# A change to a kernel

A Trainium2 kernel in raw Bass. Each change is traced through the code before it is run; then its result is given, and at the end why.

## The inputs

The reference program's inputs, by name, type and shape:

~~~text
L0_attn_a_x: float32 [4, 1024, 128]
L0_attn_a_w_wave: float32 [128, 24]
L0_attn_a_b_wave: float32 [24]
L0_attn_a_w_query: float32 [128, 128]
L0_attn_a_b_query: float32 [128]
L0_attn_a_key_weight: float32 [16]
L0_attn_a_w_se1: float32 [128, 32]
L0_attn_a_b_se1: float32 [32]
L0_attn_a_w_se2: float32 [32, 128]
L0_attn_a_b_se2: float32 [128]
L0_attn_a_w_out: float32 [128, 128]
L0_attn_b_W_in: float32 [128, 512]
L0_attn_b_W_A: float32 [256, 16]
L0_attn_b_W_B: float32 [256, 16]
L0_attn_b_W_C: float32 [256, 16]
L0_attn_b_W_out: float32 [256, 128]
L0_attn_b_norm_w: float32 [256]
L0_ffn_ln1_g: float32 [128]
L0_ffn_ln1_b: float32 [128]
L0_ffn_w_qkv: float32 [128, 384]
L0_ffn_b_qkv: float32 [384]
L0_ffn_w_o: float32 [128, 128]
L0_ffn_b_o: float32 [128]
L0_ffn_ln2_g: float32 [128]
L0_ffn_ln2_b: float32 [128]
L0_ffn_gate_w: float32 [128, 8]
L0_ffn_gate_b: float32 [8]
L0_ffn_W1: float32 [8, 128, 512]
L0_ffn_b1: float32 [8, 512]
L0_ffn_W2: float32 [8, 512, 128]
L0_ffn_b2: float32 [8, 128]
L1_attn_a_norm_w: float32 [128]
L1_attn_a_skip_w: float32 [256, 128]
L1_attn_a_in_w: float32 [256, 128]
L1_attn_a_conv_w: float32 [256, 4]
L1_attn_a_conv_b: float32 [256]
L1_attn_a_wd1: float32 [64, 256]
L1_attn_a_wd2: float32 [256, 64]
L1_attn_a_wd2_b: float32 [256]
L1_attn_a_wb: float32 [16, 256]
L1_attn_a_wc: float32 [16, 256]
L1_attn_a_A_log: float32 [256, 16]
L1_attn_a_W_D: float32 [256]
L1_attn_a_out_w: float32 [128, 256]
L1_attn_b_norm_w: float32 [128]
L1_attn_b_norm_b: float32 [128]
L1_attn_b_in_w: float32 [512, 128]
L1_attn_b_in_b: float32 [512]
L1_attn_b_conv_w: float32 [256, 1, 4]
L1_attn_b_conv_b: float32 [256]
L1_attn_b_xproj_w: float32 [33, 256]
L1_attn_b_A_log: float32 [16]
L1_attn_b_D: float32 [256]
L1_attn_b_out_w: float32 [128, 256]
L1_attn_b_out_b: float32 [128]
L1_ffn_gate_w: float32 [128, 8]
L1_ffn_gate_b: float32 [8]
L1_ffn_sw1: float32 [1, 128, 256]
L1_ffn_sb1: float32 [1, 256]
L1_ffn_sw2: float32 [1, 128, 128]
L1_ffn_sb2: float32 [1, 128]
L1_ffn_rw1: float32 [8, 128, 256]
L1_ffn_rb1: float32 [8, 256]
L1_ffn_rw2: float32 [8, 128, 128]
L1_ffn_rb2: float32 [8, 128]
L2_attn_a_attention_mask: int32 [4, 256]
L2_attn_a_ln_attn_g: float32 [128]
L2_attn_a_ln_attn_b: float32 [128]
L2_attn_a_Wq: float32 [128, 128]
L2_attn_a_bq: float32 [128]
L2_attn_a_Wk: float32 [128, 128]
L2_attn_a_bk: float32 [128]
L2_attn_a_Wv: float32 [128, 128]
L2_attn_a_bv: float32 [128]
L2_attn_a_ln_conv_g: float32 [128]
L2_attn_a_ln_conv_b: float32 [128]
L2_attn_a_conv_w: float32 [128, 32, 4]
L2_attn_a_conv_b: float32 [128]
L2_attn_a_ln_boom_g: float32 [128]
L2_attn_a_ln_boom_b: float32 [128]
L2_attn_a_Wb: float32 [512, 128]
L2_attn_a_bb: float32 [512]
L2_attn_a_Wu: float32 [128, 512]
L2_attn_a_bu: float32 [128]
L2_attn_b_W_qkv: float32 [384, 128]
L2_attn_b_b_qkv: float32 [384]
L2_attn_b_W_out: float32 [128, 128]
L2_attn_b_b_out: float32 [128]
L2_ffn_router_weight: float32 [16, 128]
L2_ffn_e_bias: float32 [16]
L2_ffn_gate_w: float32 [16, 64, 128]
L2_ffn_up_w: float32 [16, 64, 128]
L2_ffn_down_w: float32 [16, 128, 64]
L2_ffn_sh_gate_w: float32 [128, 128]
L2_ffn_sh_up_w: float32 [128, 128]
L2_ffn_sh_down_w: float32 [128, 128]
L3_attn_a_g_ln: float32 [128]
L3_attn_a_Wq: float32 [128, 128]
L3_attn_a_Wkv: float32 [128, 256]
L3_attn_a_Wo: float32 [128, 128]
L3_attn_b_Wq: float32 [128, 128]
L3_attn_b_Wk: float32 [128, 128]
L3_attn_b_Wv: float32 [128, 128]
L3_attn_b_Wo: float32 [128, 128]
L3_attn_b_Wg: float32 [16, 128]
L3_attn_b_bg: float32 [16]
L3_ffn_Wr: float32 [128, 32]
L3_ffn_br: float32 [32]
L3_ffn_Wg_s: float32 [128, 64]
L3_ffn_bg_s: float32 [64]
L3_ffn_Wu_s: float32 [128, 64]
L3_ffn_bu_s: float32 [64]
L3_ffn_Wd_s: float32 [64, 128]
L3_ffn_bd_s: float32 [128]
L3_ffn_Wg: float32 [32, 128, 64]
L3_ffn_bg: float32 [32, 64]
L3_ffn_Wu: float32 [32, 128, 64]
L3_ffn_bu: float32 [32, 64]
L3_ffn_Wd: float32 [32, 64, 128]
L3_ffn_bd: float32 [32, 128]
~~~

## The kernel

This version passes the check below. Parts that the changes do not touch are left out, as marked.

~~~python
from collections import namedtuple
from contextlib import ExitStack
import concourse.bass as bass
from concourse import mybir
F32 = mybir.dt.float32
BF16 = mybir.dt.bfloat16
I32 = mybir.dt.int32
U32 = mybir.dt.uint32
ALU = mybir.AluOpType
ACT = mybir.ActivationFunctionType
AX = mybir.AxisListType
BATCH, SEQ, C = 4, 1024, 128
TOKENS = BATCH * SEQ
TB = 512
NTB = TOKENS // TB
def semaphores(nc, stage, names):
    return namedtuple("Semaphores", names)(*(nc.alloc_semaphore(f"{stage}_{n}") for n in names.split()))
def release(nc, sems):
    nc.clear_and_free_semaphores(list(sems))
    nc.all_engine_barrier()
# ... lines 21 to 26 left out
        def sb(n, shape):
            return ctx.enter_context(nc.sbuf_tensor(f"{name}_{n}", shape, F32))
# ... lines 29 to 31 left out
        ident = sb("ident", [128, 128])
# ... lines 33 to 39 left out
        block = ctx.enter_context(nc.Block())
# ... lines 41 to 43 left out
        def _(sp):
            for n, vector in enumerate((gain, shift)):
                if vector is not None:
                    with nc.allow_non_contiguous_dma("one value per partition"):
                        sp.dma_start(par[:, n, :], vector.rearrange("(t p) -> p t", p=128)).then_inc(s.params, 16)
        @block.gpsimd
        def _(pool):
            pool.memset(average[:], 1.0 / (128 * nt)).then_inc(s.consts, 1)
            pool.memset(eps_col[:], eps).then_inc(s.consts, 1)
            pool.memset(ident[:], 0.0).then_inc(s.consts, 1)
            pool.wait_ge(s.consts, 3)
            pool.affine_select(out=ident[:], in_=ident[:], compare_op=ALU.not_equal, fill=1.0, base=0,
                               pattern=[[-1, 128]], channel_multiplier=1).then_inc(s.consts, 1)
# ... lines 57 to 150 left out
    NT = len(tiles)
# ... lines 152 to 155 left out
        def sb(n, shape, dt=F32):
            return ctx.enter_context(nc.sbuf_tensor(f"{name}_{n}", shape, dt))
# ... lines 158 to 174 left out
        ident_bf = sb("ident_bf", [128, 128], BF16)
        hb = sb("hb", [128, TB])
# ... lines 177 to 199 left out
        loads = []
# ... lines 201 to 216 left out
        block = ctx.enter_context(nc.Block())
        @block.sync
        def _(sp):
            if has_down_bias:
                sp.wait_ge(s.cleared, 1)
            with nc.allow_non_contiguous_dma("parameters, one value per partition"):
                for to, source in loads:
                    sp.dma_start(to, source).then_inc(s.loads, 16)
# ... lines 225 to 517 left out
PARTS = 3
STACK = PARTS * PARTS * DH
MAXROW = 96
# ... lines 521 to 524 left out
        def sb(n, shape, dt=F32):
            return ctx.enter_context(nc.sbuf_tensor(f"{name}_{n}", shape, dt))
# ... lines 527 to 532 left out
        hb = sb("hb", [128, TB])
# ... lines 534 to 538 left out
        written = (s.written0, s.written1)
        loads = [(wqk[:, 0, :], w["wq"]), (wqk[:, 1, :], w["wk"]), (wv[:], w["wv"])]
# ... lines 541 to 547 left out
        block = ctx.enter_context(nc.Block())
# ... lines 549 to 572 left out
        def _(pool):
            pool.memset(v_all[:, :, :, DH:DH + 1], 1.0).then_inc(s.ones, 1)
            pool.sem_inc(s.rest_ready, 1)
            with pool.Fori(0, BATCH) as b:
                for j in range(2):
                    k = b * 2 + j
                    pool.wait_ge(s.part1, k + 2)
                    pool.wait_ge(s.part3, k + 1)
                    nc.gpsimd.tensor_tensor(rest[:], full[:], part[0][:, j], ALU.subtract).then_inc(s.rest_ready, 1)
# ... lines 582 to 655 left out
def attention(nc, name, scratch, v_all, target, w):
# ... lines 657 to 659 left out
    with ExitStack() as ctx:
        def sb(n, shape, dt=F32):
            return ctx.enter_context(nc.sbuf_tensor(f"{name}_{n}", shape, dt))
# ... lines 663 to 665 left out
        max_ps = ps("max_ps", [128, 2, TB])
        o_ps = ps("o_ps", [128, TB])
        y_ps = ps("y_ps", [128, TB])
        qs = sb("qs", [128, 2, 4, SEQ], BF16)
# ... lines 670 to 676 left out
        nparts = sb("nparts", [128, 16, PARTS], BF16)
# ... lines 678 to 680 left out
        ident = sb("ident", [128, 128])
        ident_bf = sb("ident_bf", [128, 128], BF16)
        zero_bf = sb("zero_bf", [128, TB], BF16)
        o_sb = sb("o_sb", [128, TB])
        inv = sb("inv", [128, 16])
        inv_rows = sb("inv_rows", [128, TB])
# ... lines 687 to 693 stand in the diff
        LOADS = 16 * (16 + bias)
        STACKS = 16 * 4 * 6
# ... lines 696 to 698 left out
            return [(j, half * 4 + q, kh) for j in range(4) for q in range(4) for kh in range(2)
                    if not (causal and kh == 1 and half == 0)]
# ... lines 701 to 706 stand in the diff
        block = ctx.enter_context(nc.Block())
        @block.sync
        def _(sp):
# ... lines 710 to 718 left out
            sp.sem_inc(s.stack_used, 2)
            with sp.Fori(0, GROUPS // 2) as i:
                for z in range(2):
                    sp.wait_ge(s.stack_used, i * 2 + z + 1)
# ... lines 723 to 732 left out
        def _(pool):
# ... lines 734 to 746 left out
            pool.affine_select(out=total[:], in_=total[:], compare_op=ALU.not_equal, fill=1.0, base=-DH,
                               pattern=[[-32, 4]], channel_multiplier=1).then_inc(s.consts, 1)
            pool.affine_select(out=ident[:], in_=ident[:], compare_op=ALU.not_equal, fill=1.0, base=0,
                               pattern=[[-1, 128]], channel_multiplier=1).then_inc(s.consts, 1)
            pool.affine_select(out=ident_bf[:], in_=ident_bf[:], compare_op=ALU.not_equal, fill=1.0, base=0,
                               pattern=[[-1, 128]], channel_multiplier=1).then_inc(s.consts, 1)
            if causal:
                pool.affine_select(out=mask_k[:], in_=mask_k[:], compare_op=ALU.is_ge, fill=NEG, base=-384,
                                   pattern=[[1, 896]], channel_multiplier=-1).then_inc(s.consts, 1)
                pool.affine_select(out=mask_q[:], in_=mask_q[:], compare_op=ALU.is_ge, fill=NEG, base=384,
                                   pattern=[[-1, 896]], channel_multiplier=1).then_inc(s.consts, 1)
# ... lines 758 to 761 left out
            def expand(i, z):
                for half in range(2):
                    it = (i * 2 + z) * 2 + half
# ... lines 765 to 780 left out
        def _(pe):
            pe.wait_ge(s.consts, CONSTS)
            pe.wait_ge(s.ones, 1)
# ... lines 784 to 786 left out
            def maximum(G, z, half, n):
                j, q, kh = maxima(half)[n]
                k = n + (len(maxima(0)) if half else 0)
                pe.wait_ge(s.mx_read, G * NM + k + 1)
                out = max_ps[:, n % 2, :]
                diagonal = causal and kh == q // 4
                if diagonal:
                    off = (q % 4) * 128
                    nc.tensor.matmul(out, ident_bf[:], mask_q[:, 384 - off:896 - off], start=True, stop=False)
# ... lines 796 to 810 stand in the diff
                k = n + (len(units(0)) if half else 0)
                if e == 0:
                    pe.wait_ge(s.prob_ready, G * NU + k + 1)
# ... lines 814 to 824 left out
            def values(G, z, half, n, e):
                j, p = units(half)[n]
                k = n + (len(units(0)) if half else 0)
                if e == 0:
                    pe.wait_ge(s.prob_ready, G * NU + k + 3)
                if n == 0:
                    pe.wait_ge(s.o_copied, G * 2 + half + 1)
# ... lines 832 to 837 left out
            def sums(it):
                pe.wait_ge(s.o_copied, it + 2)
                pe.wait_ge(s.y_read, it + 1)
# ... lines 841 to 844 left out
            def spread(it):
                pe.wait_ge(s.inv_rows_ready, it + 1)
# ... lines 847 to 851 left out
            def project(it, g):
                pe.wait_ge(s.on_ready, it + 2)
                nc.tensor.matmul(y_ps[:], wo[:, g, :], on[:], start=True, stop=True).then_inc(s.y, 1)
            def operands(b, g):
                pe.wait_ge(stacks[g % 2], (b * 2 + g // 2 + 1) * STACKS)
                pe.wait_ge(s.vg_ready, b * 4 + g + 3)
            def half_step(b, g, half, first, last):
                G, z = b * 4 + g, g % 2
                it = G * 2 + half
# ... lines 861 to 872 stand in the diff
                        maximum(next_G, next_z, next_half, done)
                        done += 1
                    scores(G, z, half, n, 1)
                    for e in range(2):
                        if done < todo:
                            maximum(next_G, next_z, next_half, done)
# ... lines 879 to 881 left out
                    while done < todo:
                        maximum(next_G, next_z, next_half, done)
                        done += 1
                    if n == SUMS_AT and not first:
                        sums(it - 1)
                    if n == SPREAD_AT and not first:
# ... lines 888 to 902 stand in the diff
            with pe.Fori(1, BATCH - 1) as b:
# ... lines 904 to 909 left out
            sums(GROUPS * 2 - 1)
            spread(GROUPS * 2 - 1)
# ... lines 912 to 925 stand in the diff
                for n in range(nu):
                    act.wait_ge(s.sc, base + n + 1)
# ... lines 928 to 942 stand in the diff
                        half_step(i * 2 + z, z, half, last=False)
            for z in range(2):
                for half in range(2):
                    half_step(GROUPS - 2 + z, z, half, last=z == 1 and half == 1)
        @block.vector
        def _(dve):
            dve.sem_inc(s.mx_read, 2)
# ... lines 950 to 954 left out
            V.memset(ks[MAXROW:MAXROW + PARTS], 1.0).then_inc(s.ones, 1)
            def maximum(G, half, n):
                j, q, kh = maxima(half)[n]
                k = G * NM + n + (len(maxima(0)) if half else 0)
# ... lines 959 to 965 stand in the diff
                V.tensor_reduce(nmax[:], hs, AX.X, ALU.max, negate=True).then_inc(s.chain, 1)
                dve.wait_ge(s.chain, it * 5 + 1)
                V.tensor_copy(nparts[:, :, 0], nmax[:]).then_inc(s.chain, 1)
                dve.wait_ge(s.chain, it * 5 + 2)
                V.tensor_tensor(nrest[:], nmax[:], nparts[:, :, 0], ALU.subtract).then_inc(s.chain, 1)
                dve.wait_ge(s.chain, it * 5 + 3)
# ... lines 972 to 977 stand in the diff
            def weigh(it):
                dve.wait_ge(s.spread, it + 1)
                V.tensor_tensor(on[:], o_sb[:], y_ps[:], ALU.mult).then_inc(s.on_ready, 1)
            def add_output(b, g, half):
                it = (b * 4 + g) * 2 + half
                dve.wait_ge(s.y, it + 1)
# ... lines 984 to 995 left out
            def half_step(b, g, half, first, last):
                G = b * 4 + g
                it = G * 2 + half
                done = 0
                for n in range(len(units(half))):
# ... lines 1001 to 1005 left out
                    if n == SPREAD_AT and not first:
                        weigh(it - 1)
                    if n == PROJECT_AT and not first:
# ... lines 1009 to 1011 left out
                            add_output(b, g - 1, 1)
# ... lines 1013 to 1022 stand in the diff
            with dve.Fori(1, BATCH - 1) as b:
# ... lines 1024 to 1033 left out
def project(nc, name, src, outs):
    n_out, nk = len(outs), len(src)
    add = outs[0].get("add", False)
    slots = 4 if n_out % 2 == 0 else 2
    with ExitStack() as ctx:
        def sb(n, shape):
            return ctx.enter_context(nc.sbuf_tensor(f"{name}_{n}", shape, F32))
        out_ps = ctx.enter_context(nc.psum_tensor(f"{name}_ps", [128, slots, TB], F32))
        weights = sb("weights", [128, n_out, nk, 128])
        bias = sb("bias", [128, n_out])
        s = semaphores(nc, name, "loads product taken")
        loads = []
# ... lines 1046 to 1052 left out
        block = ctx.enter_context(nc.Block())
        @block.sync
        def _(sp):
            with nc.allow_non_contiguous_dma("biases, one value per partition"):
                for to, source in loads:
                    sp.dma_start(to, source).then_inc(s.loads, 16)
        @block.tensor
        def _(pe):
            pe.wait_ge(s.loads, 16 * len(loads))
            with pe.Fori(0, BATCH) as b:
                for j in range(2):
                    tok = bass.ds(b * SEQ + j * TB, TB)
# ... lines 1065 to 1070 left out
                            mm = nc.tensor.matmul(out_ps[0:o["rows"], m % slots, :],
                                                  weights[0:kr, n, k, 0:o["rows"]], src[k][0:kr, tok],
                                                  start=(k == 0), stop=(k == nk - 1))
                        mm.then_inc(s.product, 1)
        def take(engine, compute):
            engine.sem_inc(s.taken, slots)
            engine.wait_ge(s.loads, 16 * len(loads))
            with engine.Fori(0, BATCH) as b:
                for j in range(2):
                    tok = bass.ds(b * SEQ + j * TB, TB)
# ... lines 1081 to 1088 left out
            def _(dve):
                def compute(n, o, dst, ps):
                    if o.get("bias") is None:
                        return nc.vector.tensor_tensor(dst, dst, ps, ALU.add)
                    return nc.vector.scalar_tensor_tensor(out=dst, in0=ps, scalar=bias[0:o["rows"], n:n + 1],
                                                          in1=dst, op0=ALU.add, op1=ALU.add)
                take(dve, compute)
        else:
            @block.scalar
            def _(act):
                def compute(n, o, dst, ps):
                    return nc.scalar.activation(
                        dst, ps, o.get("func", ACT.Identity),
                        bias=bias[0:o["rows"], n:n + 1] if o.get("bias") is not None else 0.0)
                take(act, compute)
    release(nc, s)
def causal_conv(nc, name, tiles, weight, shift):
    nt, taps = len(tiles), 4
    with ExitStack() as ctx:
        def sb(n, shape):
            return ctx.enter_context(nc.sbuf_tensor(f"{name}_{n}", shape, F32))
        wt = sb("wt", [128, nt, taps])
        bt = sb("bt", [128, nt])
        acc = sb("acc", [128, 2, SEQ])
        s = semaphores(nc, name, "loads first chain summed done")
        block = ctx.enter_context(nc.Block())
        @block.sync
        def _(sp):
            with nc.allow_non_contiguous_dma("taps, one row per partition"):
                sp.dma_start(wt[:], weight.rearrange("(t p) k -> p t k", p=128)).then_inc(s.loads, 16)
                sp.dma_start(bt[:], shift.rearrange("(t p) -> p t", p=128)).then_inc(s.loads, 16)
# ... lines 1120 to 1151 left out
        scalars, loads = {}, []
# ... lines 1153 to 1156 left out
        block = ctx.enter_context(nc.Block())
        @block.sync
        def _(sp):
            with nc.allow_non_contiguous_dma("one value per partition"):
                for to, source in loads:
                    sp.dma_start(to, source).then_inc(s.loads, 16)
# ... lines 1163 to 1178 left out
def grouped_conv(nc, name, h, target, weight, shift):
    with ExitStack() as ctx:
        def sb(n, shape):
            return ctx.enter_context(nc.sbuf_tensor(f"{name}_{n}", shape, F32))
        ps = ctx.enter_context(nc.psum_tensor(f"{name}_ps", [128, 2, TB], F32))
# ... lines 1184 to 1186 left out
        block = ctx.enter_context(nc.Block())
        @block.sync
        def _(sp):
            sp.wait_ge(s.zeroed, 1)
            with nc.allow_non_contiguous_dma("blocks of 32"):
                for g in range(4):
                    r = slice(32 * g, 32 * g + 32)
                    sp.dma_start(wt[r, :, r], weight[:, :, r].rearrange("k i o -> i k o")).then_inc(s.loads, 16)
                sp.dma_start(bt[:], column(shift)).then_inc(s.loads, 16)
        @block.gpsimd
        def _(pool):
            pool.memset(wt[:], 0.0).then_inc(s.zeroed, 1)
# ... lines 1199 to 1211 left out
        def _(dve):
            dve.sem_inc(s.taken, 2)
            dve.wait_ge(s.loads, 80)
            with dve.Fori(0, BATCH) as b:
                for j in range(2):
                    tok = bass.ds(b * SEQ + j * TB, TB)
                    dve.wait_ge(s.product, b * 2 + j + 1)
                    nc.vector.scalar_tensor_tensor(out=target[:, tok], in0=ps[:, j, :], scalar=bt[:],
                                                   in1=target[:, tok], op0=ALU.add, op1=ALU.add).then_inc(s.taken, 1)
# ... lines 1221 to 1223 left out
        def sb(n, shape, dt=F32):
            return ctx.enter_context(nc.sbuf_tensor(f"{name}_{n}", shape, dt))
# ... lines 1226 to 1230 left out
        block = ctx.enter_context(nc.Block())
        @block.gpsimd
        def _(pool):
            pool.iota(count[:], pattern=[[1, SEQ]], base=1, channel_multiplier=0).then_inc(s.consts, 1)
            pool.memset(one[:], 1.0).then_inc(s.consts, 1)
# ... lines 1236 to 1260 left out
        def sb(n, shape):
            return ctx.enter_context(nc.sbuf_tensor(f"{name}_{n}", shape, F32))
# ... lines 1263 to 1268 left out
        block = ctx.enter_context(nc.Block())
        @block.sync
        def _(sp):
            sp.dma_start(wc[:], w_c.rearrange("(t p) n -> p t n", p=128)).then_inc(s.loads, 16)
        @block.gpsimd
        def _(pool):
            pool.memset(mean[:], 1.0 / 16).then_inc(s.consts, 1)
# ... lines 1276 to 1303 left out
def selective_scan(nc, name, u, b_rows, c_rows, y, delta=None, a_log=None, decay_rows=None):
    N, NT = 16, 2
# ... lines 1306 to 1310 left out
        def sb(n, shape, dt=F32):
            return ctx.enter_context(nc.sbuf_tensor(f"{name}_{n}", shape, dt))
        row_ps = ctx.enter_context(nc.psum_tensor(f"{name}_row_ps", [128, 2, 2, TB], F32))
        y_ps = ctx.enter_context(nc.psum_tensor(f"{name}_y_ps", [128, NT, 2, TB], F32))
        ident = sb("ident", [128, 128])
# ... lines 1316 to 1330 left out
        block = ctx.enter_context(nc.Block())
# ... lines 1332 to 1493 left out
        block = ctx.enter_context(nc.Block())
# ... lines 1495 to 1510 left out
        def _(dve):
            with dve.Fori(0, BATCH) as b:
                for t in range(nt):
                    tok = bass.ds(b * SEQ, SEQ)
                    dve.wait_ge(s.a_step, b * (3 * nt) + 3 * t + 3)
                    nc.vector.scalar_tensor_tensor(out=tiles[t][:, tok], in0=tiles[t][:, tok], scalar=0.0,
                                                   in1=a[:, t % 2], op0=ALU.max, op1=ALU.add).then_inc(s.done, 1)
# ... lines 1518 to 1522 left out
        def _(dve):
            with dve.Fori(0, BATCH) as b:
                r = rows[:, bass.ds(b * SEQ, SEQ)]
                nc.vector.tensor_scalar(r, r, -5.0, 0.0, ALU.max, ALU.min).then_inc(s.clipped, 1)
# ... lines 1527 to 1541 left out
        block = ctx.enter_context(nc.Block())
# ... lines 1543 to 1558 left out
        def _(act):
            with act.Fori(0, BATCH) as b:
                for z in range(2):
                    act.wait_ge(s.low_ready, b * 4 + z + 1)
                    nc.scalar.activation(low[:, z], low[:, z], ACT.Exp).then_inc(s.expd, 1)
    release(nc, s)
def gated_linear_attention(nc, name, q, k, v, gate, y):
    NT = 8
    with ExitStack() as ctx:
        def sb(n, shape):
            return ctx.enter_context(nc.sbuf_tensor(f"{name}_{n}", shape, F32))
# ... lines 1570 to 1582 left out
        block = ctx.enter_context(nc.Block())
        @block.gpsimd
        def _(pool):
# ... lines 1586 to 1600 left out
            pool.affine_select(out=sel_g[:], in_=sel_g[:], compare_op=ALU.is_ge, fill=0.0, base=63,
                               pattern=[[-128, NT], [-1, 128]], channel_multiplier=64).then_inc(s.consts, 1)
            n = 8
            for h in range(2):
                part = sel_j[:, :, 64 * h:64 * h + 64].rearrange("p t (i j) -> p t i j", i=8)
                pool.affine_select(out=part, in_=part, compare_op=ALU.not_equal, fill=1.0, base=-8 * h,
                                   pattern=[[-16, NT], [0, 8], [-1, 8]], channel_multiplier=1).then_inc(s.consts, 1)
                n += 1
                pool.wait_ge(s.consts, n)
            for i in range(8):
                for t in range(NT):
                    part = sum_j[:, t, 16 * t:16 * t + 16].rearrange("p (h j) -> p h j", h=2)
                    pool.affine_select(out=part, in_=part, compare_op=ALU.not_equal, fill=1.0, base=-8 * i,
                                       pattern=[[-64, 2], [-1, 8]], channel_multiplier=1).then_inc(s.consts, 1)
# ... lines 1615 to 1670 left out
        def _(dve):
# ... lines 1672 to 1674 left out
            dve.sem_inc(s.summed, 2)
            with dve.Fori(0, BATCH) as b:
                for t in range(NT):
# ... lines 1678 to 1690 left out
                    dve.wait_ge(s.summed, g + 1)
                    nc.vector.tensor_tensor(qst[:, t % 2], st[:], rep_ps[:, 0].rearrange("p j t -> p (j t)"),
                                            ALU.mult).then_inc(s.qs_ready, 1)
# ... lines 1694 to 1714 stand in the diff
        avg = sb("avg", [128, 3, SUBS])
        qk = sb("qk", [128, SUBS, H])
        pos, cell, mask, rel, env, t33 = (sb(m, [128, SUBS, S]) for m in ("pos", "cell", "mask", "rel", "env", "t33"))
        cell_i = sb("cell_i", [128, SUBS, S], I32)
        sc = sb("sc", [128, SUBS * H, S])
        first = sb("first", [128, 1])
# ... lines 1721 to 1728 stand in the diff
        block = ctx.enter_context(nc.Block())
        @block.sync
# ... lines 1731 to 1742 stand in the diff
            pool.iota(grid_i[:], pattern=[[1, S]], base=-(S // 2), channel_multiplier=0).then_inc(s.consts, 1)
            pool.iota(centre_i[:], pattern=[[128, SUBS]], base=0, channel_multiplier=1).then_inc(s.consts, 1)
# ... lines 1745 to 1772 stand in the diff
                act.wait_ge(s.wave_silu, b + 1)
                w = wave[:].rearrange("p q (f h) -> p f q h", f=3)
                nc.scalar.activation(wave_f[:, 0], w[:, 0], ACT.Sigmoid)
                nc.scalar.activation(wave_f[:, 2], w[:, 2], ACT.Sigmoid)
                nc.scalar.activation(wave_f[:, 1], w[:, 1], ACT.Tanh).then_inc(s.wave_done, 1)
                act.wait_ge(s.env_in, b + 1)
# ... lines 1779 to 1784 stand in the diff
            dve.sem_inc(s.done, 1)
            dve.wait_ge(s.loads, 16 * len(loads))
            dve.wait_ge(s.consts, 4)
            V.tensor_copy(grid[:], grid_i[:]).then_inc(s.setup, 1)
            V.tensor_copy(centre[:], centre_i[:]).then_inc(s.setup, 1)
            dve.wait_ge(s.setup, 2)
            V.scalar_tensor_tensor(out=grid_abs[:], in0=grid[:], scalar=-1.0, in1=grid[:], op0=ALU.mult,
                                   op1=ALU.max).then_inc(s.setup, 1)
            V.memset(first[:], 0.0).then_inc(s.setup, 1)
# ... lines 1794 to 1800 stand in the diff
                    def link(ins):
                        links[0] += 1
                        ins.then_inc(s.chain, 1)
                        dve.wait_ge(s.chain, k * LINKS + links[0])
                    def over_samples(a):
                        return a.unsqueeze(2).to_broadcast([128, SUBS, S])
                    def over_tiles(a, n=S):
                        return a.unsqueeze(1).to_broadcast([128, SUBS, n])
                    dve.wait_ge(s.products, k + 1)
                    link(tt(wave[:], wave_ps[:], over_tiles(b_wave[:], WH), ALU.add))
                    tt(query[:], query_ps[:], over_tiles(b_query[:], H * POS), ALU.add).then_inc(s.query_in, 1)
                    dve.wait_ge(s.query_silu, k + 1)
# ... lines 1813 to 1816 left out
                    dve.wait_ge(s.wave_done, k + 1)
# ... lines 1818 to 1853 left out
                    tt(sc[:], sc[:], wide(big[:]), ALU.subtract).then_inc(s.exp_in, 1)
                    dve.wait_ge(s.exp_done, k + 1)
                    dve.wait_ge(s.env_done, k + 1)
# ... lines 1857 to 1860 left out
                    for q in range(SUBS):
                        last = tt(sc[:, q * H:(q + 1) * H, :], sc[:, q * H:(q + 1) * H, :],
                                  env[:, q].unsqueeze(1).to_broadcast([128, H, S]), ALU.mult)
                    link(last)
                    link(V.tensor_reduce(big[:], sc[:], AX.X, ALU.add))
                    link(V.tensor_scalar(big[:], big[:], 1e-8, None, ALU.add))
                    link(V.reciprocal(big2[:], big[:]))
# ... lines 1868 to 1953 stand in the diff
    with nc.Block() as block:
        @block.vector
        def _(dve):
            with dve.Fori(0, 4) as i:
                tok = bass.ds(i * 1024, 1024)
                nc.vector.tensor_tensor(dst[:, tok], dst[:, tok], src[:, tok], ALU.add).then_inc(s.done, 1)
        @block.gpsimd
        def _(pool):
            pool.wait_ge(s.done, 4)
# ... lines 1963 to 1989 left out
def program(nc, a, x_dram, out_dram, stages):
    with ExitStack() as ctx:
        x = ctx.enter_context(nc.sbuf_tensor("x", [128, TOKENS], F32))
        xn = ctx.enter_context(nc.sbuf_tensor("xn", [128, TOKENS], F32))
# ... lines 1994 to 1996 left out
            def _(sp):
                sp.dma_start(x[:], x_dram).then_inc(s.loaded, 16)
                sp.wait_ge(s.loaded, 16)
        scratch = nc.dram_tensor("heads", (2, PARTS, BATCH * HEADS, DH, SEQ), BF16, kind="Internal").ap()
        for n in stages:
            if n in (1, 3):
# ... lines 2003 to 2013 left out
                with ExitStack() as inner:
                    h = inner.enter_context(nc.sbuf_tensor(f"hm{n}", [128, TOKENS], F32))
                    add_tile(nc, f"r{n}", x, xn)
                    norm(nc, f"nb{n}", [xn], [h], 1e-5, gain=p["ln2_g"], shift=p["ln2_b"])
                    moe(nc, f"m{n}", "L0", h, x, moe_weights("L0", p))
            if n == 0:
                p = sub_params(a, "L0_attn_a_")
                norm(nc, f"n{n}", [x], [xn], 1e-5)
                with ExitStack() as inner:
# ... lines 2023 to 2035 stand in the diff
                    pointwise(nc, f"e{n}", [(o, o, se, ALU.mult)])
# ... lines 2037 to 2162 left out
            def _(sp):
                sp.dma_start(out_dram, x[:]).then_inc(s.stored, 16)
                sp.wait_ge(s.stored, 16)
# ... lines 2166 to 2215 left out
~~~

## The check

Each version is built for the chip and then run in the instruction-level simulator with its race detector on. The run must end, and the outputs must be finite and agree with the reference within bounds. A version can fail by a data race, a semaphore race, a deadlock, NaN or inf, wrong values, a read of memory that it has not written, or a refusal by the build. The simulator fills memory that was never written with NaN and refuses most reads of bytes that still belong to an earlier tile. The race detector takes semaphore waits and drains, with what follows from them, as order. Queue order serves between TensorE's matmuls and transposes, except in the row-tile case below; on another engine it does not order a compute instruction's write after an earlier compute instruction's read, whatever the distance. It also counts as data races, when nothing orders them, two engines on one PSUM bank and 32-partition quadrant, reads included; two matmuls from different row tiles of one tiling mode into one bank and quadrant; and two Pool instructions in which different Q7 cores both read or both write the same 16 partitions, the cores being counted from each operand's start partition. A wait on an engine's compute instruction covers its earlier compute instructions. Most reads of SBUF or PSUM bytes last written under another tensor's name are refused, padding included.

## Change 1, to the kernel above

~~~diff
--- before.py
+++ after.py
@@ -687,7 +687,7 @@
         on = sb("on", [128, TB])
         mask_k = sb("mask_k", [128, 896], BF16) if causal else None
         mask_q = sb("mask_q", [128, 896], BF16) if causal else None
-        s = semaphores(nc, name, "loads consts ones stacks0 stacks1 stack_used mx mx_read chain rows_ps rows vg_ready "
+        s = semaphores(nc, name, "loads consts ones stacks0 stacks1 stack_used mx mx_read chain rows_ps rows01 rows23 vg_ready "
                                  "sc prob_ready pv o_copied sums spread inv_ready inv_rows_ready on_ready y y_read zeroed")
         stacks = (s.stacks0, s.stacks1)
         bias = w.get("bo") is not None
@@ -701,6 +701,8 @@
         def shared(half, n):
             nm = len(maxima(1 - half))
             return min(nm, -(-nm * (n + 1) // (len(units(half)) - 2)))
+        TURN_BEFORE = 2
+        TURNED = (MAXROW, 64)
         SUMS_AT, SPREAD_AT, PROJECT_AT = 1, 3, 5
         NU = len(units(0)) + len(units(1))
         NM = len(maxima(0)) + len(maxima(1))
@@ -796,15 +798,13 @@
                 nc.tensor.matmul(out, qs[0:STACK, z, j, q * 128:(q + 1) * 128],
                                  ks[0:STACK, z, j, kh * TB:(kh + 1) * TB],
                                  start=not diagonal, stop=True).then_inc(s.mx, 1)
-            def turn(G, half, j2):
-                if j2 == 0:
-                    pe.wait_ge(s.chain, (G * 2 + half) * 5 + 5)
-                pe.wait_ge(s.rows, (G * 2 + half) * 2 + j2 + 1)
-                for jj in range(2):
+            def turn(G, half):
+                pe.wait_ge(s.chain, (G * 2 + half) * 5 + 5)
+                for j in range(4):
                     for q in range(4):
-                        mm = nc.tensor.matmul(max_ps[MAXROW:MAXROW + PARTS, jj, q * 128:(q + 1) * 128],
-                                              nparts[:, (j2 * 2 + jj) * 4 + q, :], ident_bf[:],
-                                              start=True, stop=True)
+                        mm = nc.tensor.matmul(max_ps[TURNED[j // 2]:TURNED[j // 2] + PARTS, j % 2,
+                                                     q * 128:(q + 1) * 128],
+                                              nparts[:, j * 4 + q, :], ident_bf[:], start=True, stop=True)
                 mm.then_inc(s.rows_ps, 1)
             def scores(G, z, half, n, e):
                 j, p = units(half)[n]
@@ -861,12 +861,12 @@
                 nu = len(units(half))
                 next_half, next_z, next_G = 1 - half, (z + half) % 2, G + half
                 done = 0
-                pe.wait_ge(s.rows, it * 2 + 2)
+                pe.wait_ge(s.rows01, it + 1)
                 for n in range(nu):
                     todo = 0 if last else shared(half, n)
                     scores(G, z, half, n, 0)
                     if n == 0:
-                        pe.wait_ge(s.rows, it * 2 + 3)
+                        pe.wait_ge(s.rows23, it + 1)
                         if not last and half == 1:
                             operands(b, g + 1)
                     if done < todo:
@@ -888,15 +888,14 @@
                         spread(it - 1)
                     if n == PROJECT_AT and not first:
                         project(it - 1, g if half else (g + 3) % 4)
-                    if n >= nu - 2 and not last:
-                        turn(next_G, next_half, n - (nu - 2))
+                    if n == nu - TURN_BEFORE and not last:
+                        turn(next_G, next_half)
                 for e in range(2):
                     values(G, z, half, nu - 1, e)
             operands(0, 0)
             for n in range(len(maxima(0))):
                 maximum(0, 0, 0, n)
-            for j2 in range(2):
-                turn(0, 0, j2)
+            turn(0, 0)
             for g in range(4):
                 for half in range(2):
                     half_step(0, g, half, first=g + half == 0, last=False)
@@ -912,14 +911,13 @@
             project(GROUPS * 2 - 1, 3)
         @block.scalar
         def _(act):
-            act.sem_inc(s.rows, 1)
             act.sem_inc(s.prob_ready, 2)
             act.sem_inc(s.o_copied, 1)
             act.wait_ge(s.consts, CONSTS)
-            def rows(G, z, half, j2):
-                act.wait_ge(s.rows_ps, (G * 2 + half) * 2 + j2 + 1)
-                nc.scalar.activation(qs[MAXROW:MAXROW + PARTS, z, 2 * j2:2 * j2 + 2, half * TB:(half + 1) * TB],
-                                     max_ps[MAXROW:MAXROW + PARTS, :, :], ACT.Copy).then_inc(s.rows, 1)
+            def rows(G, z, half):
+                act.wait_ge(s.rows_ps, G * 2 + half + 1)
+                nc.scalar.activation(qs[MAXROW:MAXROW + PARTS, z, 2:4, half * TB:(half + 1) * TB],
+                                     max_ps[TURNED[1]:TURNED[1] + PARTS, :, :], ACT.Copy).then_inc(s.rows23, 1)
             def half_step(G, z, half, last):
                 nu = len(units(half))
                 base = G * NU + (len(units(0)) if half else 0)
@@ -928,15 +926,14 @@
                     act.wait_ge(s.pv, base + n + 1)
                     nc.scalar.activation(prob[:, n % 2], s_ps[:, n % 2], ACT.Exp,
                                          scale=SCALE).then_inc(s.prob_ready, 1)
-                    if n >= nu - 2 and not last:
-                        rows(G + half, (z + half) % 2, 1 - half, n - (nu - 2))
+                    if n == nu - TURN_BEFORE and not last:
+                        rows(G + half, (z + half) % 2, 1 - half)
                 act.wait_ge(s.pv, base + nu + 2)
                 if half == 1:
                     act.sem_inc(s.stack_used, 1)
                 act.wait_ge(s.on_ready, G * 2 + half + 1)
                 nc.scalar.activation(o_sb[:], o_ps[:], ACT.Copy).then_inc(s.o_copied, 1)
-            for j2 in range(2):
-                rows(0, 0, 0, j2)
+            rows(0, 0, 0)
             with act.Fori(0, GROUPS // 2 - 1) as i:
                 for z in range(2):
                     for half in range(2):
@@ -959,7 +956,7 @@
                 dve.wait_ge(s.mx, k + 1)
                 V.reduce_max(halves[:, 0, j * 4 + q % 4, kh:kh + 1], max_ps[:, n % 2, :],
                              AX.X).then_inc(s.mx_read, 1)
-            def split_maxima(G, half):
+            def split_maxima(G, z, half):
                 it = G * 2 + half
                 dve.wait_ge(s.mx_read, (G + half) * NM + (0 if half else len(maxima(0))) + 2)
                 hs = halves[:, 0, :, 0:1 if causal and half == 0 else 2]
@@ -972,6 +969,9 @@
                 V.tensor_copy(nparts[:, :, 1], nrest[:]).then_inc(s.chain, 1)
                 dve.wait_ge(s.chain, it * 5 + 4)
                 V.tensor_tensor(nparts[:, :, 2], nrest[:], nparts[:, :, 1], ALU.subtract).then_inc(s.chain, 1)
+                dve.wait_ge(s.rows_ps, it + 1)
+                V.tensor_copy(qs[MAXROW:MAXROW + PARTS, z, 0:2, half * TB:(half + 1) * TB],
+                              max_ps[TURNED[0]:TURNED[0] + PARTS, :, :]).then_inc(s.rows01, 1)
             def invert(it):
                 dve.wait_ge(s.sums, it + 1)
                 V.reciprocal(inv[:], y_ps[:, 0:16]).then_inc(s.inv_ready, 1)
@@ -1013,10 +1013,10 @@
                         else:
                             add_output(b - 1, 3, 1)
                 if not last:
-                    split_maxima(G + half, 1 - half)
+                    split_maxima(G + half, (g + half) % 2, 1 - half)
             for n in range(len(maxima(0))):
                 maximum(0, 0, n)
-            split_maxima(0, 0)
+            split_maxima(0, 0, 0)
             for g in range(4):
                 for half in range(2):
                     half_step(0, g, half, first=g + half == 0, last=False)
@@ -1694,21 +1694,28 @@
     release(nc, s)
 WAVE_HEADS, POS, SAMPLES = 8, 16, 33
 SUBS = TB // 128
-def wave_attention_weights(nc, name, h, rows, attn, index, p):
+def wave_attention(nc, name, h, rows, out, p):
     WH, H, S = 3 * WAVE_HEADS, WAVE_HEADS, SAMPLES
+    NT = TOKENS // 128
     with ExitStack() as ctx:
         def sb(n, shape, dt=F32):
             return ctx.enter_context(nc.sbuf_tensor(f"{name}_{n}", shape, dt))
         tok_ps = ctx.enter_context(nc.psum_tensor(f"{name}_tok_ps", [128, SUBS, 128], F32))
         query_ps = ctx.enter_context(nc.psum_tensor(f"{name}_query_ps", [128, SUBS, 128], F32))
+        turn_ps = ctx.enter_context(nc.psum_tensor(f"{name}_turn_ps", [128, 2, 512], F32))
         wave_ps = ctx.enter_context(nc.psum_tensor(f"{name}_wave_ps", [128, SUBS, WH], F32))
+        attn = sb("attn", [128, NT, H, S])
+        index = sb("index", [128, NT, S], I32)
+        vals = sb("vals", [128, 2, S, 128])
+        idx = sb("idx", [128, 2, S], I32)
+        acc = sb("acc", [128, 2, 128])
         ident = sb("ident", [128, 128])
         w_wave, w_query = sb("w_wave", [128, WH]), sb("w_query", [128, H * POS])
         b_wave, b_query, key = sb("b_wave", [128, WH]), sb("b_query", [128, H * POS]), sb("key", [128, POS])
         grid_i, grid, grid_abs = sb("grid_i", [128, S], I32), sb("grid", [128, S]), sb("grid_abs", [128, S])
         centre_i, centre = sb("centre_i", [128, SUBS], I32), sb("centre", [128, SUBS])
         hb = sb("hb", [128, TB])
-        tok = sb("tok", [128, SUBS, 128])
+        tok = sb("tok", [128, 2, SUBS, 128])
         wave = sb("wave", [128, SUBS, WH])
         wave_f = sb("wave_f", [128, 3, SUBS, H])
         query = sb("query", [128, SUBS, H * POS])
@@ -1721,8 +1728,11 @@
         zero33 = sb("zero33", [128, SUBS, S])
         big = sb("big", [128, SUBS * H])
         big2 = sb("big2", [128, SUBS * H])
-        s = semaphores(nc, name, "loads consts setup copied products tok_ready written wave_in wave_silu query_in "
-                                 "query_silu wave_done env_in env_done exp_in exp_done chain done next_first")
+        s = semaphores(nc, name, "loads consts setup copied products tok_ready wave_in wave_silu query_in "
+                                 "query_silu wave_done env_in env_done exp_in exp_done chain done next_first "
+                                 "tokens written0 written1 idx_ready gathered0 gathered1 weighted summed turned out_ready")
+        written = (s.written0, s.written1)
+        gathered = (s.gathered0, s.gathered1)
         loads = [(w_wave[:], p["w_wave"]), (w_query[:], p["w_query"]),
                  (b_wave[:], p["b_wave"].partition_broadcast(128)), (b_query[:], p["b_query"].partition_broadcast(128)),
                  (key[:], p["key_weight"].partition_broadcast(128))]
@@ -1731,12 +1741,14 @@
         def _(sp):
             for to, source in loads:
                 sp.dma_start(to, source).then_inc(s.loads, 16)
-            sp.sem_inc(s.written, 1)
-            with sp.Fori(0, NTB) as b:
-                sp.wait_ge(s.tok_ready, b + 1)
-                sp.dma_start(rows[bass.ds(b * TB, TB), :].rearrange("(q p) c -> p q c", p=128), tok[:]).then_inc(
-                    s.written, 16)
-            sp.wait_ge(s.written, 16 * NTB + 1)
+            for sem in written:
+                sp.sem_inc(sem, 1)
+            for k in range(NTB):
+                sp.wait_ge(s.tok_ready, k + 1)
+                sp.dma_start(rows[k * TB:(k + 1) * TB, :].rearrange("(q p) c -> p q c", p=128),
+                             tok[:, k % 2]).then_inc(written[k % 2], 16)
+            for sem in written:
+                sp.wait_ge(sem, 16 * (NTB // 2) + 1)
         @block.gpsimd
         def _(pool):
             pool.memset(ident[:], 0.0).then_inc(s.consts, 1)
@@ -1745,28 +1757,59 @@
             pool.wait_ge(s.consts, 3)
             pool.affine_select(out=ident[:], in_=ident[:], compare_op=ALU.not_equal, fill=1.0, base=0,
                                pattern=[[-1, 128]], channel_multiplier=1).then_inc(s.consts, 1)
+            for sem in written:
+                pool.wait_ge(sem, 16 * (NTB // 2) + 1)
+            with pool.Fori(0, NT // 2) as i:
+                for j in range(2):
+                    pool.wait_ge(s.idx_ready, i * 2 + j + 3)
+                    pool.wait_ge(s.summed, i * 2 + j + 1)
+                    pool.nop(nofuse=True)
+                    for n in range(S):
+                        pool.indirect_dma_start(
+                            out=vals[:, j, n, :], out_offset=None, in_=rows,
+                            in_offset=bass.IndirectOffsetOnAxis(ap=idx[:, j, n:n + 1], axis=0)).then_inc(
+                                gathered[j], 16)
         @block.tensor
         def _(pe):
             pe.wait_ge(s.loads, 16 * len(loads))
             pe.wait_ge(s.consts, 4)
-            with pe.Fori(0, NTB) as b:
+            def weights(b):
                 pe.wait_ge(s.copied, b + 1)
                 pe.wait_ge(s.done, b + 1)
                 for q in range(SUBS):
-                    nc.tensor.transpose(tok_ps[:, q, :], hb[:, q * 128:(q + 1) * 128], ident[:])
                     nc.tensor.matmul(wave_ps[:, q, :], hb[:, q * 128:(q + 1) * 128], w_wave[:], start=True, stop=True)
                     mm = nc.tensor.matmul(query_ps[:, q, :], hb[:, q * 128:(q + 1) * 128], w_query[:],
                                           start=True, stop=True)
                 mm.then_inc(s.products, 1)
+            def turn(k):
+                for q in range(SUBS):
+                    t, j = k * SUBS + q, q % 2
+                    pe.wait_ge(s.summed, t + 3)
+                    pe.wait_ge(s.out_ready, t + 1)
+                    nc.tensor.transpose(turn_ps[:, j, 0:128], acc[:, j, :], ident[:]).then_inc(s.turned, 1)
+            for k in range(NTB):
+                if k:
+                    pe.wait_ge(s.tok_ready, k)
+                for q in range(SUBS):
+                    c = k * TB + q * 128
+                    mm = nc.tensor.transpose(tok_ps[:, q, :], h[:, c:c + 128], ident[:])
+                mm.then_inc(s.tokens, 1)
+            weights(0)
+            weights(1)
+            with pe.Fori(0, NTB - 2) as k:
+                weights(k + 2)
+                turn(k)
+            for k in range(NTB - 2, NTB):
+                turn(k)
         @block.scalar
         def _(act):
-            with act.Fori(0, NTB) as b:
+            act.sem_inc(s.idx_ready, 2)
+            act.sem_inc(s.out_ready, 2)
+            def weights(b):
                 act.wait_ge(s.done, b + 1)
                 act.nop(nofuse=True)
                 nc.scalar.activation(hb[:], h[:, bass.ds(b * TB, TB)], ACT.Copy).then_inc(s.copied, 1)
                 act.wait_ge(s.products, b + 1)
-                act.wait_ge(s.written, b * 16 + 1)
-                nc.scalar.activation(tok[:], tok_ps[:], ACT.Copy).then_inc(s.tok_ready, 1)
                 act.wait_ge(s.query_in, b + 1)
                 nc.scalar.activation(query[:], query[:], ACT.Silu).then_inc(s.query_silu, 1)
                 nc.scalar.activation(wave[:], wave[:], ACT.Silu).then_inc(s.wave_silu, 1)
@@ -1779,6 +1822,35 @@
                 nc.scalar.activation(env[:], env[:], ACT.Exp).then_inc(s.env_done, 1)
                 act.wait_ge(s.exp_in, b + 1)
                 nc.scalar.activation(sc[:], sc[:], ACT.Exp).then_inc(s.exp_done, 1)
+            def copy_index(t, j):
+                nc.scalar.copy(idx[:, j], index[:, bass.ds(t, 1), :].rearrange(
+                    "p a s -> p (a s)")).then_inc(s.idx_ready, 1)
+            def outputs(k, last):
+                for q in range(SUBS):
+                    t, j = k * SUBS + q, q % 2
+                    act.wait_ge(s.turned, t + 1)
+                    act.nop(nofuse=True)
+                    nc.scalar.activation(out[:, bass.ds(t * 128, 128)], turn_ps[:, j, 0:128],
+                                         ACT.Copy).then_inc(s.out_ready, 1)
+                    if not last or q < SUBS - 2:
+                        act.wait_ge(s.summed, t + 3)
+                        act.wait_ge(s.done, k + (q + 2) // SUBS + 2)
+                        act.nop(nofuse=True)
+                        copy_index(t + 2, j)
+            for k in range(NTB):
+                act.wait_ge(s.tokens, k + 1)
+                act.wait_ge(written[k % 2], (k // 2) * 16 + 1)
+                nc.scalar.activation(tok[:, k % 2], tok_ps[:], ACT.Copy).then_inc(s.tok_ready, 1)
+            weights(0)
+            weights(1)
+            act.wait_ge(s.done, 2)
+            for j in range(2):
+                copy_index(j, j)
+            with act.Fori(0, NTB - 2) as k:
+                weights(k + 2)
+                outputs(k, last=False)
+            for k in range(NTB - 2, NTB):
+                outputs(k, last=k == NTB - 1)
         @block.vector
         def _(dve):
             V, tt = nc.vector, nc.vector.tensor_tensor
@@ -1794,7 +1866,22 @@
             V.memset(zero33[:], 0.0).then_inc(s.setup, 1)
             dve.wait_ge(s.setup, 5)
             LINKS = 33
-            with dve.Fori(0, BATCH) as b:
+            dve.sem_inc(s.summed, 2)
+            def gather_sum(k):
+                for q in range(SUBS):
+                    t, j = k * SUBS + q, q % 2
+                    dve.wait_ge(gathered[j], (k * 2 + q // 2 + 1) * (16 * S))
+                    for n in range(H):
+                        view = vals[:, j, :, 16 * n:16 * n + 16]
+                        weight = attn[:, bass.ds(t, 1), n, :].rearrange("p a s -> p (a s)").unsqueeze(2).to_broadcast(
+                            [128, S, 16])
+                        last = V.tensor_tensor(view, view, weight, ALU.mult)
+                    last.then_inc(s.weighted, 1)
+                    dve.wait_ge(s.weighted, t + 1)
+                    dve.wait_ge(s.out_ready, t + 1)
+                    V.tensor_reduce(acc[:, j, :], vals[:, j].rearrange("p s c -> p c s"), AX.X,
+                                    ALU.add).then_inc(s.summed, 1)
+            def weights(b):
                 for j in range(2):
                     k = b * 2 + j
                     links = [0]
@@ -1868,86 +1955,16 @@
                     tt(attn[:, bass.ds(k * SUBS, SUBS)].rearrange("p q h s -> p (q h) s"), sc[:], wide(big2[:]),
                        ALU.mult).then_inc(s.done, 1)
                     assert links[0] == LINKS, links[0]
+                    if not isinstance(b, int):
+                        gather_sum(k - 2)
                 dve.wait_ge(s.done, b * 2 + 3)
                 V.tensor_scalar(first[:], first[:], float(SEQ), None, ALU.add).then_inc(s.next_first, 1)
                 dve.wait_ge(s.next_first, b + 1)
-    release(nc, s)
-def wave_gather(nc, name, rows, attn, index, out):
-    NT, H, S = TOKENS // 128, WAVE_HEADS, SAMPLES
-    with ExitStack() as ctx:
-        def sb(n, shape, dt=F32):
-            return ctx.enter_context(nc.sbuf_tensor(f"{name}_{n}", shape, dt))
-        turn_ps = ctx.enter_context(nc.psum_tensor(f"{name}_turn_ps", [128, 2, 512], F32))
-        ident = sb("ident", [128, 128])
-        vals = sb("vals", [128, 2, S, 128])
-        idx = sb("idx", [128, 2, S], I32)
-        acc = sb("acc", [128, 2, 128])
-        s = semaphores(nc, name, "consts idx_ready gathered0 gathered1 weighted summed turned out_ready")
-        gathered = (s.gathered0, s.gathered1)
-        block = ctx.enter_context(nc.Block())
-        @block.gpsimd
-        def _(pool):
-            pool.memset(ident[:], 0.0).then_inc(s.consts, 1)
-            pool.wait_ge(s.consts, 1)
-            pool.affine_select(out=ident[:], in_=ident[:], compare_op=ALU.not_equal, fill=1.0, base=0,
-                               pattern=[[-1, 128]], channel_multiplier=1).then_inc(s.consts, 1)
-            with pool.Fori(0, NT // 2) as i:
-                for j in range(2):
-                    pool.wait_ge(s.idx_ready, i * 2 + j + 3)
-                    pool.wait_ge(s.summed, i * 2 + j + 1)
-                    pool.nop(nofuse=True)
-                    for n in range(S):
-                        pool.indirect_dma_start(
-                            out=vals[:, j, n, :], out_offset=None, in_=rows,
-                            in_offset=bass.IndirectOffsetOnAxis(ap=idx[:, j, n:n + 1], axis=0)).then_inc(
-                                gathered[j], 16)
-        @block.scalar
-        def _(act):
-            act.sem_inc(s.idx_ready, 2)
-            act.sem_inc(s.out_ready, 2)
-            def copy_index(i, j):
-                nc.scalar.copy(idx[:, j], index[:, bass.ds(i * 2 + j, 1), :].rearrange(
-                    "p a s -> p (a s)")).then_inc(s.idx_ready, 1)
-            def output(i, j):
-                act.wait_ge(s.turned, i * 2 + j + 1)
-                act.nop(nofuse=True)
-                nc.scalar.activation(out[:, bass.ds(i * 256 + j * 128, 128)], turn_ps[:, j, 0:128],
-                                     ACT.Copy).then_inc(s.out_ready, 1)
-            for j in range(2):
-                copy_index(0, j)
-            with act.Fori(0, NT // 2 - 1) as i:
-                for j in range(2):
-                    output(i, j)
-                    act.wait_ge(s.summed, i * 2 + j + 3)
-                    act.nop(nofuse=True)
-                    copy_index(i + 1, j)
-            for j in range(2):
-                output(NT // 2 - 1, j)
-        @block.vector
-        def _(dve):
-            dve.sem_inc(s.summed, 2)
-            with dve.Fori(0, NT // 2) as i:
-                for j in range(2):
-                    k = i * 2 + j
-                    dve.wait_ge(gathered[j], (i + 1) * (16 * S))
-                    for n in range(H):
-                        view = vals[:, j, :, 16 * n:16 * n + 16]
-                        w = attn[:, bass.ds(k, 1), n, :].rearrange("p a s -> p (a s)").unsqueeze(2).to_broadcast(
-                            [128, S, 16])
-                        last = nc.vector.tensor_tensor(view, view, w, ALU.mult)
-                    last.then_inc(s.weighted, 1)
-                    dve.wait_ge(s.weighted, k + 1)
-                    dve.wait_ge(s.out_ready, k + 1)
-                    nc.vector.tensor_reduce(acc[:, j, :], vals[:, j].rearrange("p s c -> p c s"), AX.X,
-                                            ALU.add).then_inc(s.summed, 1)
-        @block.tensor
-        def _(pe):
-            pe.wait_ge(s.consts, 2)
-            with pe.Fori(0, NT // 2) as i:
-                for j in range(2):
-                    pe.wait_ge(s.summed, i * 2 + j + 3)
-                    pe.wait_ge(s.out_ready, i * 2 + j + 1)
-                    nc.tensor.transpose(turn_ps[:, j, 0:128], acc[:, j, :], ident[:]).then_inc(s.turned, 1)
+            weights(0)
+            with dve.Fori(1, BATCH) as b:
+                weights(b)
+            for k in range(NTB - 2, NTB):
+                gather_sum(k)
     release(nc, s)
 def add_tile(nc, name, dst, src):
     s = semaphores(nc, name, "done")
@@ -2023,13 +2040,7 @@
                     tile = lambda m, r=128: inner.enter_context(nc.sbuf_tensor(f"{m}{n}", [r, TOKENS], F32))
                     o = tile("o")
                     rows = nc.dram_tensor("rows", (TOKENS, C), F32, kind="Internal").ap()
-                    with ExitStack() as weights:
-                        attn = weights.enter_context(nc.sbuf_tensor(
-                            "wave_attn", [128, TOKENS // 128, WAVE_HEADS, SAMPLES], F32))
-                        index = weights.enter_context(nc.sbuf_tensor(
-                            "wave_index", [128, TOKENS // 128, SAMPLES], I32))
-                        wave_attention_weights(nc, f"w{n}", xn, rows, attn, index, p)
-                        wave_gather(nc, f"g{n}", rows, attn, index, o)
+                    wave_attention(nc, f"w{n}", xn, rows, o, p)
                     se1, se = tile("se1", 32), tile("se")
                     project(nc, f"p1{n}", [o], [dict(dst=se1, func=ACT.Silu, w=[p["w_se1"]], bias=p["b_se1"])])
                     project(nc, f"p2{n}", [se1], [dict(dst=se, func=ACT.Sigmoid, w=[p["w_se2"]], bias=p["b_se2"])])
~~~

### Trace

1. Hunks in order.
 - Attention: semaphore `rows` becomes `rows01` and `rows23`. `TURN_BEFORE = 2` and `TURNED = (96, 64)` are new. The PE `turn` does all 16 matmuls in one call, into partitions 96..98 (j 0,1) and 64..66 (j 2,3) of both `max_ps` banks. The half-step waits are renamed. ACT copies j 2,3 only; DVE copies j 0,1 inside `split_maxima`, which gains `z`.
 - Wave stage: two functions merge into one. `turn_ps`, `attn`, `index`, `vals`, `idx` and `acc` become local, `tok` gets two slots, and `written` splits in two.
 - SP loop is unrolled, the gathers join the pool block, token transposes come first and read `h`, and ACT, PE and DVE interleave chunk k+2 with the gather of chunk k. The caller is adapted.

2. Turn, PSUM placement. `max_ps` is [128, 2, 512] fp32, two banks. j=0,1 go to quadrant 3, banks 0 and 1; j=2,3 go to quadrant 2, banks 0 and 1. Does a later `start=True` spoil an earlier result? The Trainium skill (PSUM) says it clears bits, not data, over bank × written quadrant, and nothing accumulates here, so no. All matmuls use 128 rows of `nparts`, so there is one row tile, and the output starts 96 and 64 are legal column positions.

3. Turn, readers. After `rows_ps`, DVE reads quadrant 3 and ACT reads quadrant 2 of the same banks. Is that a collision? The PSUM page reports that different quadrants of a bank ran clean, and the detector counts per quadrant. ACT reads from partition 64 and writes at 96, three partitions, both at quadrant starts. DVE reads and writes at 96. `qs` is bf16 in SBUF, so no PSUM write-dtype rule applies. Shapes are [3, 2, 512] on both sides.

4. Counts. `turn` number it raises `rows_ps` to it+1. ACT waits `G * 2 + half + 1`, DVE waits `it + 1`. DVE raises `rows01` to it+1, ACT raises `rows23` to it+1. PE in half-step it waits both at it+1. At it=0, the initial turn gives 1. For half 1 of g=1, b=0 (it=3), the next is G=2, half 0, it=4: PE uses z=(1+1)%2=0, and DVE passes `(g + half) % 2` = 0. ACT computes `(z + half) % 2` = 0. These agree.

5. Does PE overwrite `max_ps` before both copies are done? The next writes are `maximum` calls in the following half-step, after `pe.wait_ge(s.rows23, it + 1)` at n=0, which stands before `if done < todo`. `rows01` is waited earlier still. Before the turn, PE waits `chain` at 5 per it; DVE reaches that only after its own `mx_read` wait. Closed on both sides.

6. `scores(…, 0, 0)` runs after `rows01` alone. The old code also waited for only the first pair of heads there (`it * 2 + 2` with an initial 1), and the mapping j 0,1 is unchanged. The order of `units` is left out, but its first unit had to lie in that pair for the old wait too.

7. WAR on `qs[96:99]`: during it=2 (G=1, half 0) the copies go to half 1 columns of the same z, while current scores read half 0 columns. Earlier readers of the target columns precede the turn matmul in PE order, and `rows_ps` covers them. `nparts` is rewritten only in the next split, after DVE itself waited for this turn.

8. Is there a cycle, since DVE now waits `rows_ps` at the end of its half-step? PE at n=nu-2 needs `chain`, issued by DVE before that wait. `shared` reaches all maxima at n=nu-3: nm·(nu-2)/(nu-2). `PROJECT_AT` is 5; if nu is 8, the turn is at 6, after the project that DVE's `add_output` needs. ACT's exp at nu-2 precedes its wait, and PE's scores nu-2 precede the turn. No cycle.

9. Wave PSUM and SBUF. `tok_ps` and `query_ps` are 2 KiB each, `turn_ps` two banks, `wave_ps` 384 bytes after them: five banks, none crossed. SBUF: x, xn, o are 49152; attn 33792, index 4224, vals 33792, tok 4096, the rest under 20 KiB. About 142 KB, far below the usable 208 KiB.

10. Tokens. PE transposes from `h` after `consts` 4 (the `ident` select) and for k waits `tok_ready` k before rewriting `tok_ps`. ACT waits `tokens` k+1 and `written[k%2]` at (k//2)*16+1: k=0 gives 1, k=2 gives 17, k=7 gives 49. Can two DMAs share a semaphore in flight? DMA 2 needs `tok_ready` 3, which follows ACT's wait for DMA 0's full 16. So no. The final value is 16*4+1 = 65 on each, which pool waits before any gather of `rows`. That closes DRAM read after write.

11. Gather. Pool for t waits `idx_ready` t+3 and `summed` t+1. ACT adds 2, then copy t gives t+3. DVE adds 2, then sum t gives t+3, so t+1 means t-2 is summed and slot j is free. `gathered[j]`: t=4k+q needs (2k + q//2 + 1)*528; t=0: 528, t=6 (k=1, q=2): 4*528, and slot 0 has had t=0,2,4,6. t=31: 16*528. Correct. The next batch on one slot issues only after the previous sum, so the total cannot be met by later DMAs.

12. `idx` and `index`. `copy_index(t + 2, j)` follows `summed` t+3, so the gathers reading that slot landed. It also follows `done` k+(q+2)//4+2: q=1 needs chunk k (value k+2), q=2 needs chunk k+1 (value k+3). At k=6, q=3: 9 = 1+8, chunk 7. At k=7, only q=0,1 copy t=30,31. The first two copies follow `done` 2, which is chunk 0.

13. DVE. `weights(0)` runs chunks 0 and 1 without gathers, as b is an int. In the loop b=1, j=0 gives k=2, `gather_sum(0)`; b=3, j=1 gives `gather_sum(5)`; then 6 and 7. `attn` of chunk k-2 was followed by `dve.wait_ge(s.done, b * 2 + 3)` of the previous pair: for chunk 0 that is 3; for chunk 3, read at k=5, that is 5. The ScalarE and VectorE queue alone would not do; this wait does. The reduce waits `weighted` t+1, and `acc` reuse waits `out_ready` t+1, meaning output t-2, hence its transpose, is finished.

14. Deadlock across five queues. ACT order is weights(k+2), outputs(k); PE weights(k+2), turn(k); DVE weights(k+2), gather_sum(k). ACT's hb copy for k+2 needs `done` k+3, reached before DVE enters gather_sum(k-1). DVE's sum of t=4k needs idx copied at output t-2, in outputs(k-1). Sum of t=4k+2 needs idx copied in outputs(k) q=0, which needs sum and turn of 4k only. PE's turn(k) needs nothing after it. ACT's tail outputs(6), (7) match PE's and DVE's tails. No cycle.

15. Removed waits. ACT's old `written` wait protected `tok`, and that is now in the token loop. The transpose no longer reads `hb`; its other PE readers are still covered by `products` and `done` before ACT rewrites it. `turn_ps` banks are used by PE and ACT only, through `turned` and `out_ready`. The omitted DVE lines of `weights` cannot be checked with b as an int, but the printed ones accept it.

16. Weighing. The riskiest new access is the pair of concurrent copies out of `max_ps` against the next `maximum`; `pe.wait_ge(s.rows23, it + 1)` with the earlier `rows01` wait closes it, and the quadrants separate the two readers. Next is `attn` read on DVE's own queue, closed by the `done` wait. No fault was found; the forecast is a pass, with residual doubt in the left-out lines.

Verdict before the run: it passes the check (chance of passing: 87 in 100).

### Result

The version passed the check.

## Why change 1 passed

A near version deadlocked:

~~~text
DeadlockException: Deadlock detected!
simulate(): machine quiescent with 14 timeline(s) still parked — deadlock:
  Core 0: DVE waits for PL, PL waits for ACT, ACT waits for DVE.
  The program has branches, so an instruction said to be still to come may never run.
  Core 0: DVE is stuck at I-62954 (FusedRegOps, just before kernel.py:1868): w0_gathered0 (Sem122) is 528 and must be >= 1056. PL I-393 (DMACopy, kernel.py:1766) adds 16 on each p
~~~

From that version to this one (the hunks that bear on the fault; 8 others are left out):

~~~diff
--- before.py
+++ after.py
@@ -1875,6 +1885,4 @@
                 for j in range(2):
                     k = b * 2 + j
-                    if not isinstance(b, int) or b > 0:
-                        gather_sum(k - 2)
                     links = [0]
                     def link(ins):
@@ -1948,4 +1956,6 @@
                        ALU.mult).then_inc(s.done, 1)
                     assert links[0] == LINKS, links[0]
+                    if not isinstance(b, int):
+                        gather_sum(k - 2)
                 dve.wait_ge(s.done, b * 2 + 3)
                 V.tensor_scalar(first[:], first[:], float(SEQ), None, ALU.add).then_inc(s.next_first, 1)
~~~

The easiest break was the order of the two interleaved jobs on VectorE. In each loop pass ScalarE runs `weights(k + 2)` and then `outputs(k, last=False)`. `outputs(k)` at q=0 makes the index copy for t=4k+2, and the pool's gather waits for it.

The near version ran `gather_sum(k - 2)` before the links of chunk k. At k=2 it summed t=0 and t=1, then waited for t=2: k=0, q=2 gives (0+1+1)·528 = 1056. The message shows `w0_gathered0` at 528, which is t=0 alone. Index t=2 comes only after ScalarE finishes `weights(2)`, which waits for `query_in` 3. VectorE raises that only after the sum. The message names the ring DVE, PL, ACT, DVE; that ScalarE stood at `query_in` is likely.

In the passing version `gather_sum(k - 2)` stands after the `.then_inc(s.done, 1)` of chunk k. Every increment ScalarE's `weights` needs from VectorE is then already issued, so `outputs(0)` can be reached. Moving that call breaks this ring; the 8 hunks left out are given as not bearing on the fault, though moving the call alone was not run. The deciding rule comes from the code: each engine's in-order stream and the semaphore counts, confirmed by the message.

On a chip. No chip run of this version is shown, and a pass in the simulator leaves that open.

The trace in hindsight. Step 14 decided it: it lists VectorE's order as `weights(k+2), gather_sum(k)`. One clause there is false: the q=0 copy "needs sum and turn of 4k only". `copy_index` also waits for `done` k+2, and it stands behind all of ScalarE's `weights(k+2)`, whose `query_in` wait needs VectorE's chunk k+2. That dependency is the near version's ring. Step 16 ranked the `max_ps` copies as riskiest, whereas the near run broke on the order of sums and weights. Step 8's "if nu is 8" is a guess, since `units` is left out; step 6 also rests on its order. The pass settles both doubts for the simulated schedule, along with the unseen VectorE lines of step 15.

To carry over. When a chunked gather is interleaved with the computation of later chunks, write down each engine's order in one loop pass and check that no engine waits for a gather whose index copy stands behind work that still needs that engine.
